# A change to a kernel

A Trainium2 kernel in raw Bass. Each change is traced through the code before it is run; then its result is given, and at the end why.

## The inputs

From the reference program:

~~~python
kernel_name = 'mk_recurrent_d1_jaxref_r4_f56dfe'
_drawn_inputs = setup_inputs
def setup_inputs(seed: int=0):
    np.random.seed(seed)
    _w = jnp.asarray
    def _L0_attn_setup():
        import jax, jax.numpy as jnp
        import numpy as np
        HEADS = 16
        key = jax.random.key(seed)
        ks = jax.random.split(key, 5)
        B, T, D = (2, 512, 512)
        s = 0.02
        return {'x': jax.random.normal(ks[0], (B, T, D), dtype=jnp.float32), 'Wq': jax.random.normal(ks[1], (D, D), dtype=jnp.float32) * s, 'Wk': jax.random.normal(ks[2], (D, D), dtype=jnp.float32) * s, 'Wv': jax.random.normal(ks[3], (D, D), dtype=jnp.float32) * s, 'Wo': jax.random.normal(ks[4], (D, D), dtype=jnp.float32) * s}
    _L0_attn_in = _L0_attn_setup()
    def _L0_ffn_setup():
        import jax, jax.numpy as jnp
        import numpy as np
        LN_EPS = 1e-05
        Q_EPS = 1e-05
        def ternary_quantize(w):
            scale = jnp.mean(jnp.abs(w))
            return jnp.clip(jnp.round(w / (scale + Q_EPS)), -1.0, 1.0)
        def layernorm(x, gamma, beta):
            mu = jnp.mean(x, axis=-1, keepdims=True)
            var = jnp.mean(jnp.square(x - mu), axis=-1, keepdims=True)
            return (x - mu) * jax.lax.rsqrt(var + LN_EPS) * gamma + beta
        key = jax.random.key(seed)
        k_x, k_w = jax.random.split(key)
        B, S, D_IN, D_OUT = (4, 512, 512, 512)
        x = jax.random.normal(k_x, (B, S, D_IN), dtype=jnp.float32)
        std = np.sqrt(2.0 / D_OUT).astype(np.float32)
        weight = jax.random.normal(k_w, (D_OUT, D_IN), dtype=jnp.float32) * std
        bias = jnp.zeros((D_OUT,), dtype=jnp.float32)
        ln_gamma = jnp.ones((D_IN,), dtype=jnp.float32)
        ln_beta = jnp.zeros((D_IN,), dtype=jnp.float32)
        return {'x': x, 'weight': weight, 'bias': bias, 'ln_gamma': ln_gamma, 'ln_beta': ln_beta}
    _L0_ffn_in = _L0_ffn_setup()
    _d = {'L0_attn_x': _L0_attn_in['x'], 'L0_attn_Wq': _L0_attn_in['Wq'], 'L0_attn_Wk': _L0_attn_in['Wk'], 'L0_attn_Wv': _L0_attn_in['Wv'], 'L0_attn_Wo': _L0_attn_in['Wo'], 'L0_ffn_weight': _L0_ffn_in['weight'], 'L0_ffn_bias': _L0_ffn_in['bias'], 'L0_ffn_ln_gamma': _L0_ffn_in['ln_gamma'], 'L0_ffn_ln_beta': _L0_ffn_in['ln_beta']}
    _x0 = _d['L0_attn_x']
    _d['L0_attn_x'] = jax.random.normal(jax.random.fold_in(jax.random.key(seed), 1), (2, 2048, 512), dtype=_x0.dtype)
    del _x0
    return _d
def setup_inputs(seed=0):
    import zlib
    import numpy as np
    out = dict(_drawn_inputs(seed))
    spreads = {'L0_ffn_bias': (0.0, 0.8), 'L0_ffn_ln_gamma': (1.0, 0.6), 'L0_ffn_ln_beta': (0.0, 0.8)}
    factors = {'L0_attn_Wq': 8.0, 'L0_attn_Wk': 8.0}
    for name, (base, spread) in spreads.items():
        noise = np.random.default_rng([zlib.crc32(name.encode()), seed]).standard_normal(out[name].shape)
        drawn = base * np.exp(spread * noise) if base else spread * noise
        out[name] = jnp.asarray(drawn.astype(out[name].dtype))
    for name, factor in factors.items():
        out[name] = (out[name] * factor).astype(out[name].dtype)
    return out
~~~

## The kernel

This version passes the check below. Parts that the changes do not touch are left out, as marked.

~~~python
from contextlib import ExitStack
import concourse.bass as bass
from concourse import mybir
F32 = mybir.dt.float32
F32R = mybir.dt.float32r
BF16 = mybir.dt.bfloat16
F16 = mybir.dt.float16
ACT = mybir.ActivationFunctionType
ALU = mybir.AluOpType
AX = mybir.AxisListType
P = 128
B, T, D, H = 2, 2048, 512, 16
DH = D // H
KT = D // P
HQ = P // DH
NQ = H // HQ
NQUAD = B * NQ
CW = 512
NCH = T // CW
CT = CW // P
NT = T // P
SCALE = float(T) ** -0.5
EPS = 1e-5
BIG = 1e30
STACK = 3 * DH
MROW = STACK
NSTEP = sum(CT * c + CT for c in range(NCH))
STEPS = [(c, j) for c in range(NCH) for j in range(CT * c + CT)]
NPAIR = HQ // 2
START = 8
MAX_END = 36
# ... lines 32 to 45 left out
MAXB = sorted(((max(i for i, _, _ in segs), h, segs, h * NT * CT + slot, step)
               for h in range(HQ) for segs, slot, step in max_banks()), key=lambda m: m[0] // (NT // 2))
NMB = len(MAXB)
NLOW = sum(m[0] < NT // 2 for m in MAXB)
def width(s):
    c, j = STEPS[s]
    return CW - max(0, j - CT * c) * P
def sums_in_pe(j):
    return j > 0 and j % 2 == 0
def max_slots():
    parts = []
    for s, (c, j) in enumerate(STEPS[:MAX_END]):
        for part in range(HQ + 1 + sums_in_pe(j)):
            parts.append((s, part, width(min(s + 1, NSTEP - 1)) if part < HQ else HQ * width(s)))
    whole, past, k, slots = sum(p[2] for p in parts), 0, 0, {}
    for s, part, time in parts:
        past += time
        upto = NMB * past // whole
        slots[s, part] = range(k, upto)
        k = upto
    return slots
SLOTS = max_slots()
def max_share(s):
    mine = [k for (step, _), ks in SLOTS.items() if step == s for k in ks]
    return mine
def ring(s):
    return sum(1 for c, j in STEPS[:s] if j) % 2
def ring_before(s):
    with_ring = [i for i in range(-NSTEP, s) if STEPS[i % NSTEP][1] and ring(i % NSTEP) == ring(s)]
    return with_ring[-1]
def sums_before(s):
    return NPAIR * sum(1 for c, j in STEPS[:s] if j % 2)
NSUM = sums_before(NSTEP)
def build(nc, x, Wq, Wk, Wv, Wo, Wf, bias, gamma, beta, out):
    top = ExitStack()
    with top:
        def sem(name):
            return top.enter_context(nc.semaphore(name))
        def sbuf(stack, name, shape, dt):
            return stack.enter_context(nc.sbuf_tensor(name, shape, dt))
        def psum(stack, name, shape):
            return stack.enter_context(nc.psum_tensor(name, shape, F32))
        q_hi = nc.dram_tensor("q_hi", [B * D, T], F32).ap()
        q_lo = nc.dram_tensor("q_lo", [B * D, T], F32).ap()
        k_hi = nc.dram_tensor("k_hi", [B * D, T], F32).ap()
        k_lo = nc.dram_tensor("k_lo", [B * D, T], F32).ap()
        v_quad = nc.dram_tensor("v_quad", [NQUAD * P, NT * P], F32).ap()
        v_cum = nc.dram_tensor("v_cum", [B * D, T], F32).ap()
        m_rows = nc.dram_tensor("m_rows", [NQUAD * HQ, T], F32).ap()
        gate = nc.dram_tensor("gate", [B * T, D], F32).ap()
        num_t = nc.dram_tensor("num_t", [B * D, T], F32).ap()
        l_rows = nc.dram_tensor("l_rows", [B * H, T], F32).ap()
        r_rows = nc.dram_tensor("r_rows", [B * H, T], F32).ap()
# ... lines 99 to 132 left out
        psW = psT[3]
        pa.close()
        pc = ExitStack()
        Qs = [sbuf(pc, f"Qs{i}", [P, HQ, T], F32R) for i in range(2)]
        Ks = [sbuf(pc, f"Ks{i}", [P, HQ, T], F32R) for i in range(2)]
        Vs = [sbuf(pc, f"Vs{i}", [P, NT, P], F32) for i in range(2)]
        Pb = [[sbuf(pc, f"Pb{i}_{p}", [P, 2, CW], F32) for p in range(NPAIR)] for i in range(2)]
        acc = [[sbuf(pc, f"acc{i}_{p}", [P, 2, CW], F32) for p in range(NPAIR)] for i in range(2)]
        cum = sbuf(pc, "cum", [P, T], F32)
        later = sbuf(pc, "later", [P, T], F16)
        E = sbuf(pc, "E", [P, T], F32)
# ... lines 144 to 158 left out
        psL = psum(pc, "psL", [P, CW])
        pc.close()
        pd = ExitStack()
        wo_s = sbuf(pd, "wo_s", [P, KT, D], F32)
        wo_h = sbuf(pd, "wo_h", [P, KT, D], F32R)
        wo_l = sbuf(pd, "wo_l", [P, KT, D], F32R)
        lr = sbuf(pd, "lr", [P, CW], F32)
        rb = [sbuf(pd, f"rb{i}", [P, KT, CW], F32) for i in range(2)]
        ac = [sbuf(pd, f"ac{i}", [P, KT, CW], F32) for i in range(2)]
        ah = [sbuf(pd, f"ah{i}", [P, KT, CW], F32R) for i in range(2)]
        al = [sbuf(pd, f"al{i}", [P, KT, CW], F32R) for i in range(2)]
        xr = [sbuf(pd, f"xr{i}", [P, CT, D], F32) for i in range(2)]
        gr = [sbuf(pd, f"gr{i}", [P, CT, D], F32) for i in range(2)]
        oo = [sbuf(pd, f"oo{i}", [P, CT, D], F32) for i in range(2)]
# ... lines 173 to 199 left out
        st_out = [sem(f"st_out{i}") for i in range(4)]
# ... lines 201 to 204 left out
        cs_out = [sem(f"cs_out{i}") for i in range(NQ)]
        zb_done = sem("zb_done")
        gs_done = sem("gs_done")
        gs_out = [sem(f"gs_out{i}") for i in range(2)]
# ... lines 209 to 226 left out
        pv_done = sem("pv_done")
# ... lines 228 to 233 left out
        ost_done = sem("ost_done")
        lst_done = sem("lst_done")
        ost_out = [sem(f"ost_out{i}") for i in range(2)]
        lst_out = sem("lst_out")
        wo_in = sem("wo_in")
        wo_done = sem("wo_done")
        lr_in = sem("lr_in")
        lrec_done = sem("lrec_done")
        r_out = sem("r_out")
        r_in = [sem(f"r_in{i}") for i in range(2)]
        d_in = [sem(f"d_in{i}") for i in range(2)]
        mul_done = sem("mul_done")
        ah_done = sem("ah_done")
        al_done = sem("al_done")
        D_full = sem("D_full")
        sg_done = sem("sg_done")
        oo_done = sem("oo_done")
        oo_out = [sem(f"oo_out{i}") for i in range(2)]
        x_v = x.rearrange("b (c j p) d -> (b c) p j d", p=P, j=CT)
        out_v = out.rearrange("b (c j p) d -> (b c) p j d", p=P, j=CT)
        gate_t = gate.rearrange("(n p) d -> n p d", p=P)
        gate_v = gate.rearrange("(n j p) d -> n p j d", p=P, j=CT)
        w_q, w_k, w_v, w_o, w_f = (w.rearrange("(k p) n -> p k n", p=P) for w in (Wq, Wk, Wv, Wo, Wf))
        NTU = 2 * KT
        NPU = 3 * KT + CT
        NCHUNK = B * NCH
        last_step = [STEPS.index((c, CT * c + CT - 1)) for c in range(NCH)]
        credited = [mrow_done, m0_out, P_full, yl_done, yf_done, V_full, vs_out, gs_done, cs_done, zb_done, carry_done, ost_done, lst_done, L_full, mrow_in, pv_done, sum_done, SE_done, NE_done, exp_done, mx_done, sub_done, oo_done, sg_done, E_done,
                    *st_out, *gs_out, *cs_out, *ost_out, lst_out, *oo_out, mul_done]
        block = top.enter_context(nc.Block())
        def phase_a_over(eng):
            for s in range(4):
                eng.wait_ge(st_out[s], START + NCHUNK * 2 * 32)
            eng.wait_ge(vs_out, START + NCHUNK * NQ * 16)
            for m in range(NQ):
                eng.wait_ge(cs_out[m], START + NCHUNK * 16)
            for s in range(2):
                eng.wait_ge(gs_out[s], START + NCHUNK * (CT // 2) * 16)
            eng.wait_ge(carry_done, START + NCHUNK * NQ)
            eng.wait_ge(T_full, KT + NCHUNK * NTU)
            eng.wait_ge(V_full, START + NCHUNK * NQ)
            eng.wait_ge(P_full, START + NCHUNK * NPU)
        def attention_over(eng):
            for s in range(2):
                eng.wait_ge(ost_out[s], START + NQUAD * NCH // 2 * 16)
            eng.wait_ge(L_full, START + NQUAD * NCH)
            eng.wait_ge(NE_done, START + NQUAD * NCH)
            eng.wait_ge(ost_done, START + NQUAD * NCH)
            eng.wait_ge(lst_out, START + NQUAD * NCH * 16)
        def quads(eng, body):
            with eng.Fori(0, NQUAD // 2 - 1) as i:
                body(2 * i, 0, True, True)
                body(2 * i + 1, 1, True, True)
            body(NQUAD - 2, 0, True, False)
            body(NQUAD - 1, 1, False, False)
        @block.sync
        def _(sp):
            sp.dma_start(xt[0][:], w_f).then_inc(xt_in[0], 16)
            sp.dma_start(xt[1][:], w_q).then_inc(xt_in[1], 16)
            for s in credited:
                sp.sem_inc(s, START)
            for k in range(KT):
                sp.dma_start(gam[:, k:k + 1], gamma.rearrange("(k p u) -> k p u", p=P, u=1)[k]).then_inc(bias_in, 16)
                sp.dma_start(bet[:, k:k + 1], beta.rearrange("(k p u) -> k p u", p=P, u=1)[k]).then_inc(bias_in, 16)
            sp.dma_start(bias_b[:], bias.rearrange("(u n) -> u n", u=1).broadcast_to([P, D])).then_inc(bias_in, 16)
            sp.wait_ge(xt_used, 1)
            sp.dma_start(xt[0][:], w_k).then_inc(xt_in[0], 16)
# ... lines 301 to 327 left out
            def load_half(qn, par, half):
                cols = slice(half * T // 2, (half + 1) * T // 2)
                def heads(a):
                    return a[bass.ds(qn * P, P), cols].rearrange("(h d) t -> d h t", d=DH)
                into = (kq_low, kq_high)[half][par]
                for g, (qa, ka) in enumerate(((q_hi, k_hi), (q_lo, k_hi), (q_hi, k_lo))):
                    rows = slice(g * DH, (g + 1) * DH)
                    sp.dma_start(Qs[par][rows, :, cols].bitcast(F32), heads(qa)).then_inc(into, 16)
                    sp.dma_start(Ks[par][rows, :, cols].bitcast(F32), heads(ka)).then_inc(into, 16)
            def load_values(qn, par):
                sp.dma_start(Vs[par][:], v_quad[bass.ds(qn * P, P), :].rearrange("p (j n) -> p j n", n=P)).then_inc(v_in[par], 16)
            def store_maxima(m, par):
                sp.wait_ge(mrow_done, START + 2 * m + 1)
                sp.dma_start(Qs[par][MROW:MROW + 1, :, :].bitcast(F32), mrow[0][:].bitcast(F32)).then_inc(mrow_in, 16)
                sp.wait_ge(mrow_done, START + 2 * m + 2)
                sp.dma_start(m_rows[bass.ds(m * HQ, HQ), :].rearrange("h (i p) -> (h i) p", p=P), mrow[1][:].bitcast(F32)).then_inc(m0_out, 16)
            def chunk_sums(m, c):
                cols = slice(c * CW, (c + 1) * CW)
                sp.wait_ge(SE_done, START + (m - 1) * NCH + c + 1)
                sp.wait_ge(ost_done, START + (m - 1) * NCH + c + 1)
                sp.dma_start(cum[:, cols], v_cum[bass.ds(m * P, P), cols]).then_inc(cum_in[c], 16)
                if c == 0:
                    sp.wait_ge(sub_done, START + m * NCH)
                    sp.dma_start(tot[:], v_cum[bass.ds(m * P, P), T - 1:T],
                                 allow_slow_non_contiguous=True).then_inc(cum_in[c], 16)
                sp.wait_ge(lst_done, START + (m - 1) * NCH + c + 1)
                sp.wait_ge(m0_out, START + (m + 1) * 16)
                for h in range(HQ):
                    sp.dma_start(E[h * DH:(h + 1) * DH, cols],
                                 m_rows[bass.ds(m * HQ + h, 1), cols].broadcast_to([DH, CW])).then_inc(e_in[c], 16)
            def store_chunk(qn, c):
                cols = slice(c * CW, (c + 1) * CW)
                sp.wait_ge(ost_done, START + qn * NCH + c + 1).then_inc(sp_waited, 1)
                sp.dma_start(num_t[bass.ds(qn * P, P), cols], ost[c % 2][:]).then_inc(ost_out[c % 2], 16)
                sp.wait_ge(lst_done, START + qn * NCH + c + 1).then_inc(sp_waited, 1)
                sp.dma_start(l_rows[bass.ds(qn * HQ, HQ), cols], lst[::DH, :]).then_inc(lst_out, 16)
            for half in range(2):
                load_half(0, 0, half)
# ... lines 366 to 369 left out
            store_maxima(0, 0)
            for c in range(NCH - 1):
                chunk_sums(0, c)
            def quad(qn, par, more, load):
                chunk_sums(qn, NCH - 1)
                for c in range(NCH - 1):
                    store_chunk(qn, c)
                if load:
                    sp.wait_ge(pv_done, START + qn * NSTEP + STEPS.index((NCH - 1, NT // 2)))
                    load_half(qn + 2, par, 0)
                if more:
                    store_maxima(qn + 1, 1 - par)
                    for c in range(NCH - 1):
                        chunk_sums(qn + 1, c)
                store_chunk(qn, NCH - 1)
                if load:
                    sp.wait_ge(pv_done, START + (qn + 1) * NSTEP)
                    load_half(qn + 2, par, 1)
                    load_values(qn + 2, par)
            quads(sp, quad)
            attention_over(sp)
            sp.dma_start(wo_s[:], w_o).then_inc(wo_in, 16)
            sp.dma_start(lr[:], l_rows.rearrange("r (a w) -> (r a) w", w=CW)).then_inc(lr_in, 16)
            sp.wait_ge(lrec_done, 1)
            sp.dma_start(r_rows.rearrange("r (a w) -> (r a) w", w=CW), lr[:]).then_inc(r_out, 16)
            sp.wait_ge(r_out, 16)
            with sp.Fori(0, B) as b:
                for c in range(NCH):
                    n = b * NCH + c
                    for l in ((0, 1) if c == 0 else (c + 1,) if c < NCH - 1 else ()):
                        sp.wait_ge(mul_done, START + (b * NCH + l - 1) * KT)
                        for k in range(KT):
                            for h in range(HQ):
                                sp.dma_start(rb[l % 2][h * DH:(h + 1) * DH, k, :],
                                             r_rows[bass.ds(b * H + k * HQ + h, 1), l * CW:(l + 1) * CW].broadcast_to([DH, CW])).then_inc(r_in[l % 2], 16)
                    sp.wait_ge(oo_done, START + (n + 1) * CT)
                    sp.dma_start(out_v[n], oo[c % 2][:]).then_inc(oo_out[c % 2], 16)
            for s in range(2):
                sp.wait_ge(oo_out[s], START + NCHUNK // 2 * 16)
        @block.gpsimd
        def _(pool):
# ... lines 411 to 413 left out
            g.memset(mhalf[:], -0.5).then_inc(const_a, 1)
            pool.wait_ge(const_a, 3)
            g.affine_select(out=ident[:], in_=ones[:], compare_op=ALU.is_equal, fill=0.0, base=0,
                            pattern=[[1, P]], channel_multiplier=-1).then_inc(const_a, 1)
            pool.wait_ge(const_a, 4)
            with pool.Fori(0, B) as b:
                for c in range(NCH):
# ... lines 421 to 452 left out
            def quad(qn, par, more, load):
                for s, (c, j) in enumerate(STEPS):
                    o = max(0, j - CT * c) * P
                    step = qn * NSTEP + s
                    if j == (1 if c == 0 else 3):
                        k = qn * NCH + c
                        cols = slice(c * CW, (c + 1) * CW)
                        pool.wait_ge(sub_done, START + k + 1)
                        pool.wait_ge(E_done, START + k + 1)
                        g.tensor_tensor(cum[:, cols], cum[:, cols], E[:, cols], ALU.mult).then_inc(SE_done, 1)
                        pool.wait_ge(SE_done, START + k + 1)
                        g.tensor_tensor(E[:, cols], later[:, cols], E[:, cols], ALU.mult).then_inc(NE_done, 1)
                    if j % 2:
                        if j == 1:
                            pool.wait_ge(pv_done, START + step)
                        for p in range(NPAIR):
                            pool.wait_ge(exp_done, START + step * NPAIR + p + 1)
                            pool.wait_ge(sum_done, START + qn * NSUM + sums_before(s) + p - (1 if j > 1 else 0))
                            g.tensor_tensor(acc[c % 2][p][:, :, o:], acc[c % 2][p][:, :, o:], Pb[ring(s)][p][:, :, o:], ALU.add).then_inc(sum_done, 1)
            quads(pool, quad)
            attention_over(pool)
            with pool.Fori(0, B) as b:
                for c in range(NCH):
                    n = b * NCH + c
                    pool.wait_ge(d_in[c % 2], (b * 2 + c // 2 + 1) * 48)
                    pool.wait_ge(r_in[c % 2], (b * 2 + c // 2 + 1) * H * 16)
                    for k in range(KT):
                        g.tensor_tensor(ac[c % 2][:, k, :], ac[c % 2][:, k, :], rb[c % 2][:, k, :], ALU.mult).then_inc(mul_done, 1)
        @block.scalar
        def _(act):
            a = nc.scalar
            for k in range(KT):
                act.wait_ge(T_full, k + 1)
                a.copy(wf_t[:, k, :], psT[k % 2][:]).then_inc(wf_done, 1)
            act.wait_ge(bias_in, (2 * KT + 1) * 16)
            with act.Fori(0, B) as b:
                for c in range(NCH):
                    n = b * NCH + c
                    Xh = xh[(c + 1) % 2]
                    def x_high(m, X, k):
                        act.wait_ge(T_full, KT + m * NTU + k + 1)
                        a.copy(X[:, k, :], psT[k % 2][:]).then_inc(xh_done, 1)
                    def y_whole(m, k):
                        act.wait_ge(T_full, KT + m * NTU + KT + k + 1)
                        act.wait_ge(yl_done, START + m * KT + max(0, k - 1))
                        a.activation(yf[k % 2][:], psT[k % 2][:], ACT.Identity, bias=bet[:, k:k + 1],
                                     scale=gam[:, k:k + 1]).then_inc(yf_done, 1)
# ... lines 500 to 523 left out
            def max_rows(m):
                for i in range(2):
                    act.wait_ge(M_full, m * (NMB + 2) + NMB + i + 1)
                    act.wait_ge((mrow_in, m0_out)[i], START + m * 16)
                    a.copy(mrow[i][:], psM[i][0:HQ * NT, 0:P]).then_inc(mrow_done, 1)
            max_rows(0)
            def quad(qn, par, more, load):
                for s, (c, j) in enumerate(STEPS):
                    o = max(0, j - CT * c) * P
                    step = qn * NSTEP + s
                    if j == 0:
                        W = acc[c % 2]
                        act.wait_ge(L_full, START + qn * NCH + c - 1)
                    else:
                        W = Pb[ring(s)]
                        before = ring_before(s)
                        act.wait_ge(pv_done, START + qn * NSTEP + before + 1)
                        if STEPS[before % NSTEP][1] % 2:
                            act.wait_ge(sum_done, START + qn * NSUM + (sums_before(before + 1) if before >= 0 else 0))
                    for p in range(NPAIR):
                        act.wait_ge(S_full, step * NPAIR + p + 1)
                        a.activation(W[p][:, :, o:], psS[p][:, :, o:], ACT.Exp, scale=SCALE).then_inc(exp_done, 1)
                    if j == (0 if c == 0 else 2):
                        act.wait_ge(e_in[c], (qn + 1) * HQ * 16)
                        cols = slice(c * CW, (c + 1) * CW)
                        a.activation(E[:, cols], E[:, cols], ACT.Exp, scale=SCALE).then_inc(E_done, 1)
                        act.wait_ge(cum_in[c], (qn + 1) * (32 if c == 0 else 16))
                        a.activation(cum[:, cols], cum[:, cols], ACT.Identity, bias=tot[:, 0:1], scale=-1.0).then_inc(sub_done, 1)
                    if s == MAX_END + 1 and more:
                        max_rows(qn + 1)
            quads(act, quad)
            attention_over(act)
            with act.Fori(0, B) as b:
                for c in range(NCH):
                    n = b * NCH + c
                    act.wait_ge(oo_done, START + (n - 1) * CT)
                    act.dma_start(ac[c % 2][:], num_t[bass.ds(b * D, D), c * CW:(c + 1) * CW].rearrange("(k p) w -> p k w", p=P)).then_inc(d_in[c % 2], 16)
                    act.dma_start(xr[c % 2][:], x_v[n]).then_inc(d_in[c % 2], 16)
                    act.dma_start(gr[c % 2][:], gate_v[n]).then_inc(d_in[c % 2], 16)
                    for k in range(KT):
                        act.wait_ge(mul_done, START + n * KT + k + 1)
                        a.copy(ah[c % 2][:, k, :], ac[c % 2][:, k, :]).then_inc(ah_done, 1)
        @block.vector
        def _(dve):
            v = nc.vector
            dve.wait_ge(xt_in[0], 16)
            v.tensor_reduce(wabs[:], xt[0][:], AX.XY, ALU.add, apply_absolute_value=True).then_inc(wabs_done, 1)
            dve.wait_ge(wtot_done, 1)
            v.tensor_scalar(wsc[:, 0:1], psW[:, 0:1], 1.0 / (D * D), EPS, ALU.mult, ALU.add).then_inc(wprep, 1)
            dve.wait_ge(wprep, 1)
            v.tensor_scalar(wsc[:, 1:2], wsc[:, 0:1], 0.5, None, ALU.mult).then_inc(wprep, 1)
            v.tensor_scalar(wsc[:, 2:3], wsc[:, 0:1], -0.5, None, ALU.mult).then_inc(wprep, 1)
            dve.wait_ge(wprep, 3)
            v.tensor_scalar(zn[:], xt[0][:], wsc[:, 2:3], None, ALU.is_lt).then_inc(wprep, 1)
# ... lines 578 to 609 left out
                    def norm(m, l, i):
                        if i == 0:
                            dve.wait_ge(xt_in[l % 2], (3 + 2 * b + l // 2) * 16)
                            layernorm(m, 0, xt[l % 2], xn, xt_used, KT + m * NTU)
                        else:
                            dve.wait_ge(xt_used, 4 + m + 1)
                            layernorm(m, 1, xn, zn, zn_done, KT + m * NTU)
                    def x_low(m, l, k):
                        dve.wait_ge(xh_done, m * KT + k + 1)
                        v.tensor_tensor(xl[l % 2][:, k, :], psT[k % 2][:], xh[l % 2][:, k, :].bitcast(F32), ALU.subtract).then_inc(xl_done, 1)
                    def y_parts(m, l, k):
                        dve.wait_ge(yf_done, START + m * KT + k + 1)
                        v.tensor_copy(yh[l % 2][:, k, :], yf[k % 2][:]).then_inc(yh_done, 1)
                        dve.wait_ge(yh_done, m * KT + k + 1)
                        v.tensor_tensor(yl[l % 2][:, k, :], yf[k % 2][:], yh[l % 2][:, k, :].bitcast(F32), ALU.subtract).then_inc(yl_done, 1)
                    def low(k):
                        dve.wait_ge(hi_done, n * 2 * NQ + k + 1)
                        v.tensor_tensor(st_lo[k % 4][:], psP[k % 4][:], st_hi[k % 4][:].bitcast(F32), ALU.subtract).then_inc(lo_done, 1)
# ... lines 628 to 666 left out
            def maxima(m, banks):
                flat = mx[:].rearrange("p a b -> p (a b)")
                for k in banks:
                    _, _, segs, first, step = MAXB[k]
                    w, ns = segs[0][2], len(segs)
                    dve.wait_ge(M_full, m * (NMB + 2) + k + 1)
                    v.tensor_reduce(flat[:, first:first + step * (ns - 1) + 1:step],
                                    psM[k % 2][:, 0:ns * w].rearrange("p (a b) -> p a b", a=ns), AX.X, ALU.max).then_inc(mx_done, 1)
            def row_maxima(m):
                dve.wait_ge(mx_done, START + (m + 1) * NMB)
                v.tensor_reduce(mred[:], mx[:], AX.X, ALU.max).then_inc(mred_done, 1)
                dve.wait_ge(mred_done, 2 * m + 1)
                v.tensor_tensor(mmax[:], mred[:], zrow[:].rearrange("p a b -> p (a b)"), ALU.max).then_inc(mred_done, 1)
                dve.wait_ge(mred_done, 2 * m + 2)
                v.tensor_scalar(mneg[:, 0:HQ * NT], mmax[:], -1.0, None, ALU.mult).then_inc(mneg_done, 1)
                v.tensor_scalar(mneg[:, HQ * NT:], mmax[:], 0.0, -1.0, ALU.max, ALU.mult).then_inc(mneg_done, 1)
            maxima(0, range(NMB))
            row_maxima(0)
            def quad(qn, par, more, load):
                def numerators(c):
                    k = qn * NCH + c
                    dve.wait_ge(pv_done, START + qn * NSTEP + last_step[c] + 1)
                    dve.wait_ge(SE_done, START + k + 1)
                    dve.wait_ge(ost_out[c % 2], START + (qn * (NCH // 2) + c // 2) * 16)
                    v.tensor_tensor(ost[c % 2][:], psO[:], cum[:, c * CW:(c + 1) * CW], ALU.add).then_inc(ost_done, 1)
                def denominators(c):
                    k = qn * NCH + c
                    dve.wait_ge(L_full, START + k + 1)
                    dve.wait_ge(NE_done, START + k + 1)
                    dve.wait_ge(lst_out, START + k * 16)
                    v.tensor_tensor(lst[:], psL[:], E[:, c * CW:(c + 1) * CW], ALU.add).then_inc(lst_done, 1)
                for s, (c, j) in enumerate(STEPS):
                    if j == 0 and c > 0:
                        numerators(c - 1)
                    if j == 1 and c > 0:
                        denominators(c - 1)
                    if more:
                        maxima(qn + 1, max_share(s))
                    if s == MAX_END and more:
                        row_maxima(qn + 1)
                numerators(NCH - 1)
                denominators(NCH - 1)
            quads(dve, quad)
            attention_over(dve)
            dve.wait_ge(lr_in, 16)
            v.reciprocal(lr[:], lr[:]).then_inc(lrec_done, 1)
            dve.wait_ge(wo_in, 16)
            v.tensor_copy(wo_h[:], wo_s[:]).then_inc(wo_done, 1)
            dve.wait_ge(wo_done, 1)
            v.tensor_tensor(wo_l[:], wo_s[:], wo_h[:].bitcast(F32), ALU.subtract).then_inc(wo_done, 1)
            with dve.Fori(0, B) as b:
                for c in range(NCH):
                    n = b * NCH + c
                    for k in range(KT):
                        dve.wait_ge(ah_done, n * KT + k + 1)
                        v.tensor_tensor(al[c % 2][:, k, :], ac[c % 2][:, k, :], ah[c % 2][:, k, :].bitcast(F32), ALU.subtract).then_inc(al_done, 1)
                    dve.wait_ge(d_in[c % 2], (b * 2 + c // 2 + 1) * 48)
                    dve.wait_ge(oo_out[c % 2], START + (b * 2 + c // 2) * 16)
                    for j in range(CT):
                        dve.wait_ge(D_full, n * CT + j + 1)
                        v.tensor_tensor(sg[j % 2][:], psD[4 * (c % 2) + j][:], gr[c % 2][:, j, :], ALU.mult).then_inc(sg_done, 1)
                        dve.wait_ge(sg_done, START + n * CT + j + 1)
                        v.tensor_tensor(oo[c % 2][:, j, :], sg[j % 2][:], xr[c % 2][:, j, :], ALU.add).then_inc(oo_done, 1)
        @block.tensor
        def _(pe):
            t = nc.tensor
            pe.wait_ge(const_a, 4)
            pe.wait_ge(wabs_done, 1)
            t.matmul(psW[:, 0:1], ones[:], wabs[:], start=True, stop=True).then_inc(wtot_done, 1)
            pe.wait_ge(tern_done, KT)
            for k in range(KT):
# ... lines 738 to 743 left out
            with pe.Fori(0, B) as b:
                for c in range(NCH):
                    n = b * NCH + c
                    X, XL, Y, YL = xh[c % 2], xl[c % 2], yh[c % 2], yl[c % 2]
                    def transposes(bank, src, at, full):
                        for j in range(CT):
                            ins = t.transpose(psT[bank][:, j * P:(j + 1) * P], src[:, j, at * P:(at + 1) * P], ident[:])
                        ins.then_inc(full, 1)
                    def turn_x(m, k):
                        pe.wait_ge(xt_used, 4 + m + 1)
                        if k < 2:
                            pe.wait_ge(yf_done, START + m * KT + k - 1)
                        else:
                            pe.wait_ge(xl_done, m * KT + k - 1)
                        transposes(k % 2, xn, k, T_full)
                    def turn_z(m, k):
                        pe.wait_ge(zn_done, m + 1)
                        if k < 2:
                            pe.wait_ge(xl_done, m * KT + KT - 1 + k)
                        else:
                            pe.wait_ge(yf_done, START + m * KT + k - 1)
                        transposes(k % 2, zn, k, T_full)
# ... lines 766 to 812 left out
            def max_scores(m, par, banks):
                Q, K = Qs[par], Ks[par]
# ... lines 815 to 832 left out
            def max_turn(m):
                for i in range(2):
                    pe.wait_ge(mneg_done, 2 * m + i + 1).then_inc(pe_waited, 1)
                    t.transpose(psM[i][0:HQ * NT, 0:P], mneg[:, i * HQ * NT:(i + 1) * HQ * NT].bitcast(F32), ident[:]).then_inc(M_full, 1)
            max_scores(0, 0, range(NMB))
            max_turn(0)
            def quad(qn, par, more, load):
                Q, K, V = Qs[par], Ks[par], Vs[par]
# ... lines 841 to 854 left out
                def values(s, between):
# ... lines 856 to 859 left out
                    W = acc[c % 2] if j == 0 else Pb[ring(s)]
# ... lines 861 to 877 left out
                def row_sums(c):
                    pe.wait_ge(sum_done, START + qn * NSUM + sums_before(last_step[c] + 1))
                    for h in range(HQ):
                        ins = t.matmul(psL[h * DH:(h + 1) * DH, :], ones[:, 0:DH], acc[c % 2][h // 2][:, h % 2, :],
                                       start=False, stop=True, skip_group_check=True)
                    ins.then_inc(L_full, 1)
# ... lines 884 to 888 left out
                    def between(part):
                        if more:
                            max_scores(qn + 1, 1 - par, SLOTS.get((s, part), ()))
# ... lines 892 to 899 left out
                        max_turn(qn + 1)
                row_sums(NCH - 1)
            quads(pe, quad)
            attention_over(pe)
            pe.wait_ge(wo_done, 2)
            with pe.Fori(0, B) as b:
                for c in range(NCH):
                    n = b * NCH + c
                    A, L, out_banks = ah[c % 2], al[c % 2], psD[4 * (c % 2):4 * (c % 2) + 4]
                    for j in range(CT):
                        pe.wait_ge(sg_done, START + (n - 2) * CT + j + 1)
                        for k in range(KT):
                            if j == 0:
                                pe.wait_ge(ah_done, n * KT + k + 1)
                            for w in (wo_h, wo_l):
                                t.matmul(out_banks[j][:], A[:, k, j * P:(j + 1) * P], w[:, k, :],
                                         start=(k == 0 and w is wo_h), stop=False)
                    pe.wait_ge(al_done, (n + 1) * KT)
                    for j in range(CT):
                        for k in range(KT):
                            ins = t.matmul(out_banks[j][:], L[:, k, j * P:(j + 1) * P], wo_h[:, k, :],
                                           start=False, stop=(k == KT - 1))
                        ins.then_inc(D_full, 1)
_INS = ["L0_attn_x", "L0_attn_Wq", "L0_attn_Wk", "L0_attn_Wv", "L0_attn_Wo", "L0_ffn_weight", "L0_ffn_bias",
        "L0_ffn_ln_gamma", "L0_ffn_ln_beta"]
def kernel(**inputs):
# ... lines 926 to 930 left out
    for name in _INS:
        a = np.ascontiguousarray(inputs[name])
        arrays[f"in_{name}"] = a
        args.append(nc.dram_tensor(f"in_{name}", a.shape, mybir.dt.from_np(a.dtype), kind="ExternalInput").ap())
    out = nc.dram_tensor("out_0", (B, T, D), F32, kind="ExternalOutput").ap()
# ... lines 936 to 939 left out
~~~

## The check

Each version is built for the chip and then run in the instruction-level simulator with its race detector on. The run must end, and the outputs must be finite and agree with the reference within bounds. A version can fail by a data race, a semaphore race, a deadlock, NaN or inf, wrong values, a read of memory that it has not written, or a refusal by the build. The simulator fills memory that was never written with NaN and refuses most reads of bytes that still belong to an earlier tile.

## Change 1, to the kernel above

~~~diff
--- before.py
+++ after.py
@@ -133,9 +133,11 @@
         psW = psT[3]
         pa.close()
         pc = ExitStack()
-        Qs = [sbuf(pc, f"Qs{i}", [P, HQ, T], F32R) for i in range(2)]
-        Ks = [sbuf(pc, f"Ks{i}", [P, HQ, T], F32R) for i in range(2)]
-        Vs = [sbuf(pc, f"Vs{i}", [P, NT, P], F32) for i in range(2)]
+        Qs, Ks, Vs = [], [], []
+        for i in range(2):
+            Qs.append(sbuf(pc, f"Qs{i}", [P, HQ, T], F32R))
+            Ks.append(sbuf(pc, f"Ks{i}", [P, HQ, T], F32R))
+            Vs.append(sbuf(pc, f"Vs{i}", [P, NT, P], F32))
         Pb = [[sbuf(pc, f"Pb{i}_{p}", [P, 2, CW], F32) for p in range(NPAIR)] for i in range(2)]
         acc = [[sbuf(pc, f"acc{i}_{p}", [P, 2, CW], F32) for p in range(NPAIR)] for i in range(2)]
         cum = sbuf(pc, "cum", [P, T], F32)
@@ -159,14 +161,18 @@
         psL = psum(pc, "psL", [P, CW])
         pc.close()
         pd = ExitStack()
-        wo_s = sbuf(pd, "wo_s", [P, KT, D], F32)
+        lr = sbuf(pd, "lr", [P, H * T // P], F32)
         wo_h = sbuf(pd, "wo_h", [P, KT, D], F32R)
         wo_l = sbuf(pd, "wo_l", [P, KT, D], F32R)
-        lr = sbuf(pd, "lr", [P, CW], F32)
+        ac = [sbuf(pd, f"ac{i}", [P, KT, CW], F32) for i in range(2)]
         rb = [sbuf(pd, f"rb{i}", [P, KT, CW], F32) for i in range(2)]
-        ac = [sbuf(pd, f"ac{i}", [P, KT, CW], F32) for i in range(2)]
-        ah = [sbuf(pd, f"ah{i}", [P, KT, CW], F32R) for i in range(2)]
-        al = [sbuf(pd, f"al{i}", [P, KT, CW], F32R) for i in range(2)]
+        ah = [sbuf(pd, "ah0", [P, KT, CW], F32R)]
+        al = [sbuf(pd, "al0", [P, KT, CW], F32R)]
+        wo_s = rb[1]
+        ac += [sbuf(pd, f"ac{i}", [P, KT, CW], F32) for i in range(2, NCH)]
+        rb += [sbuf(pd, f"rb{i}", [P, KT, CW], F32) for i in range(2, NCH)]
+        ah.append(sbuf(pd, "ah1", [P, KT, CW], F32R))
+        al.append(sbuf(pd, "al1", [P, KT, CW], F32R))
         xr = [sbuf(pd, f"xr{i}", [P, CT, D], F32) for i in range(2)]
         gr = [sbuf(pd, f"gr{i}", [P, CT, D], F32) for i in range(2)]
         oo = [sbuf(pd, f"oo{i}", [P, CT, D], F32) for i in range(2)]
@@ -240,8 +246,9 @@
         lr_in = sem("lr_in")
         lrec_done = sem("lrec_done")
         r_out = sem("r_out")
-        r_in = [sem(f"r_in{i}") for i in range(2)]
-        d_in = [sem(f"d_in{i}") for i in range(2)]
+        r_in = [sem(f"r_in{i}") for i in range(NCH)]
+        ac_in = [sem(f"ac_in{i}") for i in range(NCH)]
+        xg_in = [sem(f"xg_in{i}") for i in range(2)]
         mul_done = sem("mul_done")
         ah_done = sem("ah_done")
         al_done = sem("al_done")
@@ -259,7 +266,7 @@
         NCHUNK = B * NCH
         last_step = [STEPS.index((c, CT * c + CT - 1)) for c in range(NCH)]
         credited = [mrow_done, m0_out, P_full, yl_done, yf_done, V_full, vs_out, gs_done, cs_done, zb_done, carry_done, ost_done, lst_done, L_full, mrow_in, pv_done, sum_done, SE_done, NE_done, exp_done, mx_done, sub_done, oo_done, sg_done, E_done,
-                    *st_out, *gs_out, *cs_out, *ost_out, lst_out, *oo_out, mul_done]
+                    *st_out, *gs_out, *cs_out, *ost_out, lst_out, *oo_out, mul_done, al_done, D_full]
         block = top.enter_context(nc.Block())
         def phase_a_over(eng):
             for s in range(4):
@@ -286,6 +293,12 @@
                 body(2 * i + 1, 1, True, True)
             body(NQUAD - 2, 0, True, False)
             body(NQUAD - 1, 1, False, False)
+        def numerators(b, c):
+            return num_t[bass.ds(b * D, D), c * CW:(c + 1) * CW].rearrange("(k p) w -> p k w", p=P)
+        def batches(eng, body):
+            with eng.Fori(0, B - 1) as b:
+                body(b, True)
+            body(B - 1, False)
         @block.sync
         def _(sp):
             sp.dma_start(xt[0][:], w_f).then_inc(xt_in[0], 16)
@@ -370,10 +383,37 @@
             store_maxima(0, 0)
             for c in range(NCH - 1):
                 chunk_sums(0, c)
+            def denominators(b):
+                sp.dma_start(lr[:], l_rows[bass.ds(b * H, H), :].rearrange("r (a w) -> (r a) w", w=H * T // P)).then_inc(lr_in, 16)
+            def reciprocals(b):
+                sp.wait_ge(lrec_done, b + 1)
+                sp.dma_start(r_rows[bass.ds(b * H, H), :].rearrange("r (a w) -> (r a) w", w=H * T // P), lr[:]).then_inc(r_out, 16)
+                sp.wait_ge(r_out, (b + 1) * 16)
+            def spread(b, c):
+                for k in range(KT):
+                    for h in range(HQ):
+                        sp.dma_start(rb[c][h * DH:(h + 1) * DH, k, :],
+                                     r_rows[bass.ds(b * H + k * HQ + h, 1), c * CW:(c + 1) * CW].broadcast_to([DH, CW])).then_inc(r_in[c], 16)
             def quad(qn, par, more, load):
                 chunk_sums(qn, NCH - 1)
-                for c in range(NCH - 1):
-                    store_chunk(qn, c)
+                if not more:
+                    sp.wait_ge(pv_done, START + (NQUAD - 1) * NSTEP)
+                    sp.wait_ge(lst_out, START + NQ * NCH * 16)
+                    denominators(0)
+                    sp.dma_start(wo_s[:], w_o).then_inc(wo_in, 16)
+                store_chunk(qn, 0)
+                if not more:
+                    reciprocals(0)
+                    for i in range(2):
+                        sp.wait_ge(ost_out[i], START + NQ * NCH // 2 * 16)
+                        sp.dma_start(ac[i][:], numerators(0, i)).then_inc(ac_in[i], 16)
+                store_chunk(qn, 1)
+                if not more:
+                    spread(0, 0)
+                store_chunk(qn, 2)
+                if not more:
+                    sp.wait_ge(wo_done, 2)
+                    spread(0, 1)
                 if load:
                     sp.wait_ge(pv_done, START + qn * NSTEP + STEPS.index((NCH - 1, NT // 2)))
                     load_half(qn + 2, par, 0)
@@ -388,22 +428,21 @@
                     load_values(qn + 2, par)
             quads(sp, quad)
             attention_over(sp)
-            sp.dma_start(wo_s[:], w_o).then_inc(wo_in, 16)
-            sp.dma_start(lr[:], l_rows.rearrange("r (a w) -> (r a) w", w=CW)).then_inc(lr_in, 16)
-            sp.wait_ge(lrec_done, 1)
-            sp.dma_start(r_rows.rearrange("r (a w) -> (r a) w", w=CW), lr[:]).then_inc(r_out, 16)
-            sp.wait_ge(r_out, 16)
-            with sp.Fori(0, B) as b:
+            sp.dma_start(ac[2][:], numerators(0, 2)).then_inc(ac_in[2], 16)
+            spread(0, 2)
+            def batch(b, more):
+                if more:
+                    denominators(b + 1)
                 for c in range(NCH):
                     n = b * NCH + c
-                    for l in ((0, 1) if c == 0 else (c + 1,) if c < NCH - 1 else ()):
-                        sp.wait_ge(mul_done, START + (b * NCH + l - 1) * KT)
-                        for k in range(KT):
-                            for h in range(HQ):
-                                sp.dma_start(rb[l % 2][h * DH:(h + 1) * DH, k, :],
-                                             r_rows[bass.ds(b * H + k * HQ + h, 1), l * CW:(l + 1) * CW].broadcast_to([DH, CW])).then_inc(r_in[l % 2], 16)
+                    if c == 0 or more:
+                        if c == 1:
+                            reciprocals(b + 1)
+                        sp.wait_ge(mul_done, START + n * KT)
+                        spread(b if c == 0 else b + 1, (c - 1) % NCH)
                     sp.wait_ge(oo_done, START + (n + 1) * CT)
                     sp.dma_start(out_v[n], oo[c % 2][:]).then_inc(oo_out[c % 2], 16)
+            batches(sp, batch)
             for s in range(2):
                 sp.wait_ge(oo_out[s], START + NCHUNK // 2 * 16)
         @block.gpsimd
@@ -470,14 +509,12 @@
                             pool.wait_ge(sum_done, START + qn * NSUM + sums_before(s) + p - (1 if j > 1 else 0))
                             g.tensor_tensor(acc[c % 2][p][:, :, o:], acc[c % 2][p][:, :, o:], Pb[ring(s)][p][:, :, o:], ALU.add).then_inc(sum_done, 1)
             quads(pool, quad)
-            attention_over(pool)
             with pool.Fori(0, B) as b:
                 for c in range(NCH):
-                    n = b * NCH + c
-                    pool.wait_ge(d_in[c % 2], (b * 2 + c // 2 + 1) * 48)
-                    pool.wait_ge(r_in[c % 2], (b * 2 + c // 2 + 1) * H * 16)
+                    pool.wait_ge(ac_in[c], (b + 1) * 16)
+                    pool.wait_ge(r_in[c], (b + 1) * H * 16)
                     for k in range(KT):
-                        g.tensor_tensor(ac[c % 2][:, k, :], ac[c % 2][:, k, :], rb[c % 2][:, k, :], ALU.mult).then_inc(mul_done, 1)
+                        g.tensor_tensor(ac[c][:, k, :], ac[c][:, k, :], rb[c][:, k, :], ALU.mult).then_inc(mul_done, 1)
         @block.scalar
         def _(act):
             a = nc.scalar
@@ -552,17 +589,30 @@
                     if s == MAX_END + 1 and more:
                         max_rows(qn + 1)
             quads(act, quad)
+            def high(n, c):
+                act.wait_ge(D_full, START + (n - 1) * CT)
+                for k in range(KT):
+                    act.wait_ge(mul_done, START + n * KT + k + 1)
+                    a.copy(ah[c % 2][:, k, :], ac[c][:, k, :]).then_inc(ah_done, 1)
+            def load_xg(n, c):
+                act.dma_start(xr[c % 2][:], x_v[n]).then_inc(xg_in[c % 2], 16)
+                act.dma_start(gr[c % 2][:], gate_v[n]).then_inc(xg_in[c % 2], 16)
+            high(0, 0)
             attention_over(act)
-            with act.Fori(0, B) as b:
+            load_xg(0, 0)
+            def batch(b, more):
                 for c in range(NCH):
                     n = b * NCH + c
-                    act.wait_ge(oo_done, START + (n - 1) * CT)
-                    act.dma_start(ac[c % 2][:], num_t[bass.ds(b * D, D), c * CW:(c + 1) * CW].rearrange("(k p) w -> p k w", p=P)).then_inc(d_in[c % 2], 16)
-                    act.dma_start(xr[c % 2][:], x_v[n]).then_inc(d_in[c % 2], 16)
-                    act.dma_start(gr[c % 2][:], gate_v[n]).then_inc(d_in[c % 2], 16)
-                    for k in range(KT):
-                        act.wait_ge(mul_done, START + n * KT + k + 1)
-                        a.copy(ah[c % 2][:, k, :], ac[c % 2][:, k, :]).then_inc(ah_done, 1)
+                    follows = more or c < NCH - 1
+                    if follows:
+                        high(n + 1, (c + 1) % NCH)
+                    if c == 0 or more:
+                        act.wait_ge(al_done, START + n * KT)
+                        act.dma_start(ac[(c - 1) % NCH][:], numerators(b if c == 0 else b + 1, (c - 1) % NCH)).then_inc(ac_in[(c - 1) % NCH], 16)
+                    if follows:
+                        act.wait_ge(oo_done, START + n * CT)
+                        load_xg(n + 1, (c + 1) % NCH)
+            batches(act, batch)
         @block.vector
         def _(dve):
             v = nc.vector
@@ -680,6 +730,9 @@
                 dve.wait_ge(mred_done, 2 * m + 2)
                 v.tensor_scalar(mneg[:, 0:HQ * NT], mmax[:], -1.0, None, ALU.mult).then_inc(mneg_done, 1)
                 v.tensor_scalar(mneg[:, HQ * NT:], mmax[:], 0.0, -1.0, ALU.max, ALU.mult).then_inc(mneg_done, 1)
+            def reciprocals(b):
+                dve.wait_ge(lr_in, (b + 1) * 16)
+                v.reciprocal(lr[:], lr[:]).then_inc(lrec_done, 1)
             maxima(0, range(NMB))
             row_maxima(0)
             def quad(qn, par, more, load):
@@ -700,6 +753,12 @@
                         numerators(c - 1)
                     if j == 1 and c > 0:
                         denominators(c - 1)
+                        if c == 1 and not more:
+                            reciprocals(0)
+                            dve.wait_ge(wo_in, 16)
+                            v.tensor_copy(wo_h[:], wo_s[:]).then_inc(wo_done, 1)
+                            dve.wait_ge(wo_done, 1)
+                            v.tensor_tensor(wo_l[:], wo_s[:], wo_h[:].bitcast(F32), ALU.subtract).then_inc(wo_done, 1)
                     if more:
                         maxima(qn + 1, max_share(s))
                     if s == MAX_END and more:
@@ -707,26 +766,26 @@
                 numerators(NCH - 1)
                 denominators(NCH - 1)
             quads(dve, quad)
-            attention_over(dve)
-            dve.wait_ge(lr_in, 16)
-            v.reciprocal(lr[:], lr[:]).then_inc(lrec_done, 1)
-            dve.wait_ge(wo_in, 16)
-            v.tensor_copy(wo_h[:], wo_s[:]).then_inc(wo_done, 1)
-            dve.wait_ge(wo_done, 1)
-            v.tensor_tensor(wo_l[:], wo_s[:], wo_h[:].bitcast(F32), ALU.subtract).then_inc(wo_done, 1)
-            with dve.Fori(0, B) as b:
+            def low(n, c):
+                for k in range(KT):
+                    dve.wait_ge(ah_done, n * KT + k + 1)
+                    v.tensor_tensor(al[c % 2][:, k, :], ac[c][:, k, :], ah[c % 2][:, k, :].bitcast(F32), ALU.subtract).then_inc(al_done, 1)
+            low(0, 0)
+            def batch(b, more):
+                if more:
+                    reciprocals(b + 1)
                 for c in range(NCH):
                     n = b * NCH + c
-                    for k in range(KT):
-                        dve.wait_ge(ah_done, n * KT + k + 1)
-                        v.tensor_tensor(al[c % 2][:, k, :], ac[c % 2][:, k, :], ah[c % 2][:, k, :].bitcast(F32), ALU.subtract).then_inc(al_done, 1)
-                    dve.wait_ge(d_in[c % 2], (b * 2 + c // 2 + 1) * 48)
+                    if more or c < NCH - 1:
+                        low(n + 1, (c + 1) % NCH)
+                    dve.wait_ge(xg_in[c % 2], (b * 2 + c // 2 + 1) * 32)
                     dve.wait_ge(oo_out[c % 2], START + (b * 2 + c // 2) * 16)
                     for j in range(CT):
-                        dve.wait_ge(D_full, n * CT + j + 1)
+                        dve.wait_ge(D_full, START + n * CT + j + 1)
                         v.tensor_tensor(sg[j % 2][:], psD[4 * (c % 2) + j][:], gr[c % 2][:, j, :], ALU.mult).then_inc(sg_done, 1)
                         dve.wait_ge(sg_done, START + n * CT + j + 1)
                         v.tensor_tensor(oo[c % 2][:, j, :], sg[j % 2][:], xr[c % 2][:, j, :], ALU.add).then_inc(oo_done, 1)
+            batches(dve, batch)
         @block.tensor
         def _(pe):
             t = nc.tensor
@@ -900,7 +959,8 @@
                         max_turn(qn + 1)
                 row_sums(NCH - 1)
             quads(pe, quad)
-            attention_over(pe)
+            pe.wait_ge(ost_done, START + NQUAD * NCH)
+            pe.wait_ge(lst_done, START + NQUAD * NCH)
             pe.wait_ge(wo_done, 2)
             with pe.Fori(0, B) as b:
                 for c in range(NCH):
~~~

### Trace

1. The diff, hunk by hunk.
- Attention SBUF: `Qs`, `Ks`, `Vs` are allocated interleaved per parity instead of list by list.
- Projection SBUF: `lr` shrinks to 256 columns and comes first; `ac` and `rb` grow to four each; `wo_s = rb[1]`; `ah0`, `al0` come before `ac2`, `ac3`, `rb2`, `rb3`, `ah1`, `al1`.
- Semaphores: `d_in` is replaced by `ac_in[4]` and `xg_in[2]`; `r_in` goes to 4.
- `credited` gains `al_done` and `D_full`.
- New helpers `numerators(b, c)` and `batches`.
- sync: in the last quad it loads `lr`, `wo_s`, `ac0`, `ac1` and spreads `rb0`, `rb1`; then a peeled batch loop.
- gpsimd: `attention_over` is dropped, with buffers and semaphores per chunk.
- scalar: `high` runs one chunk ahead; `ac` reloads and x/gate loads are reordered.
- vector: reciprocals and the Wo split move into quad 7; `low` runs one chunk ahead; `D_full` wait is offset.
- tensor: `attention_over` becomes waits on `ost_done` and `lst_done`. No other tensor line changes.

2. Layout. HQ=4, T=2048, so `Qs` and `Ks` are 32 KiB and `Vs` 8 KiB. Relative to the phase base: Qs0 0-32, Ks0 32-64, Vs0 64-72, Qs1 72-104, Ks1 104-136, Vs1 136-144. Projection: lr 0-1, wo_h 1-9, wo_l 9-17, ac0 17-25, ac1 25-33, rb0 33-41, rb1/wo_s 41-49, ah0 49-57, al0 57-65, ac2 65-73, ac3 73-81, rb2 81-89, rb3 89-97, ah1 97-105, al1 105-113, then xr, gr, oo up to 161. Both phases start at the same base, going by the printed closes. The new set adds 32+8 KiB against the old one minus wo_s (8) and 3 of lr; it ends about where acc begins, inside the attention footprint, so space is no concern.

3. Does an early write hit live quad 7 data? Quad 7 uses parity 1, from 72 KiB up. Early writes are lr, wo_s, wo_h, wo_l, ac0, ac1, rb0, rb1, ah0, al0, all below 65. Their former owner is quad 6, and sync first executes `sp.wait_ge(pv_done, START + (NQUAD - 1) * NSTEP)`, i.e. 8+280: every value matmul of quad 6. The same kind of threshold gates the reload of `Qs[par]` by `load_half(qn + 2, par, 1)`. ac2 crosses into Qs1, but its load follows `attention_over(sp)`. Nothing collides there.

4. DRAM reads in quad 7. `denominators(0)` reads l_rows 0..15, written by quads 0..3, 16 stores. `lst_out` ≥ 8+256. Can later stores fill the count? The vector engine waits `lst_out` ≥ START + k*16 before refilling `lst`, so store k+1 is issued only after store k has landed; the count is serial. `numerators(0, i)` waits `ost_out[i]` ≥ 8+128, eight stores per parity, serial in the same way. Both hold.

5. Could quad 7 deadlock? The vector engine at (c=1, j=1) does `denominators(0)` first, then waits `lr_in` 16 and `wo_in` 16. Sync issues those after `chunk_sums(7, 3)`, which needs ost_done and lst_done at 8+28, reached at the end of quad 6. `store_chunk(7, 0)` needs counts reached just before the reciprocal. `reciprocals(0)` needs lrec_done 1. No cycle appears.

6. `wo_s` aliases rb1. `spread(0, 1)` overwrites it after `sp.wait_ge(wo_done, 2)`, the increment of the last reader. Closed by that line.

7. rb reuse. For batch 0, c=1: wait mul_done ≥ 8+4, then `spread(1, 0)`; chunk 0's four products are exactly 8+4. For c=0 of batch 1: wait 8+16, then rb3 of chunk 3. Each `r_in[c]` gets 16 DMAs of 16 = 256 = H*16 per batch, and the second batch's start follows the pool's wait on the first. `lr` is rewritten only after `sp.wait_ge(r_out, 16)`. All consistent.

8. ac reuse. Scalar at n waits `al_done` ≥ START + n*KT, then reloads the buffer of chunk n-1. With the credit of 8, `low(n-1)` brings al_done to 8+4n. That matches, and `low` itself waits on ah_done, so the scalar read is over too.

9. ah and al reuse. `high(n)` waits D_full ≥ START+(n-1)*4, which is the end of chunk n-2, the previous user of that parity. The vector waits on D_full were rewritten to `START + n * CT + j + 1`. D_full is consistent among its consumers.

10. The other newly credited semaphore is `al_done`. Its consumers are scalar (offset by START) and tensor. The tensor block still reads:
`pe.wait_ge(al_done, (n + 1) * KT)`
The diff's tensor hunk touches only the lines before `pe.wait_ge(wo_done, 2)`. Question: what does this wait now guarantee? Sync did `sem_inc(al_done, 8)` at the start of the kernel. For n=0 the threshold is 4, already met at 8. For n=1 it is 8, met by the credit alone. For n=2 it is 12, which only says `low(0)` is done. For n=7 it is 32, i.e. six chunks of low. The tensor engine is released two chunks early on every trip.

11. Does another line order the access? The next instructions read `L[:, k, j * P:(j + 1) * P]` with L = `al[0]`, written by the vector engine's `low(0, 0)`. Before them, the tensor engine waits on ost_done and lst_done at 8+32, wo_done 2, sg_done (credited, free for n=0) and ah_done. On the vector engine `low(0, 0)` comes after `denominators(3)` of quad 7, whose increment is lst_done 8+32, so that count precedes low. ah_done comes from the scalar copies, which also precede low. None of them follows any write of al0. The 32 matmuls on `A` in between give time, not order. For n=1, ah_done again precedes `low(1)`, and sg_done at 8+(1-2)*4+j+1 is at most 8. For n=2, sg_done reaches chunk 0 only; on the vector engine `low(1)` precedes the `sg` of chunk 0, but `low(2)` comes after it, so al0's second write is unordered as well.

12. Could it be a semaphore race instead? The credit long precedes any `low` increment, so thresholds 4 and 8 are met by the credit alone; later increments all come from one in-order engine. The fault is in the bytes of al, a read unordered with its write. If the read came first it would pick up old Ks0 bytes, but the missing order exists on every schedule.

13. Remaining places. PSUM for the projection: final ost_done and lst_done cover psO and psL; the last exp precedes the last value matmuls. xr and gr load after `attention_over(act)`, and oo is written after xg_in. Lines of `scores` and `values` are left out.

14. Weighing. The early loads, the aliasing and the ring arithmetic hold. One fault is certain on every schedule: `al_done` is credited with 8 while the tensor wait stays at `(n + 1) * KT`, so the tensor read of `al[0]` is unordered with the vector write. The forecast is that the race detector reports a data race on al; wrong values could only follow behind it.

Verdict before the run: it fails with a data race (chance of passing: 3 in 100).

### Result

The version failed with a data race.

~~~text
RaceCondition: Single-core race (core 0)
READ(al0) without proper synchronization with prior op WRITE(al0) which is DVE instruction #1700, but this READ is only synchronized with DVE instructions through #1699.
Prior Instruction I-7891 : DVE TensorTensor wait:S[ah_done]>=1 out=[dt.float32r@al0_set:[[2048, 128], [1, 512]]] in=[dt.float32@ac0_set:[[2048, 128], [1, 512]], dt.float32@ah0_set:[[2048, 128], [1, 512]]] op=AluOpType.subtract  update:S[al_done]++1
Current Instruction I-15111 :  PE Matmult wait:S[al_done]>=R[PE_tmp_15108] out=[dt.float32@psD0_set:[[512, 128], [1, 512]]] in=[dt.float32r@wo_h_set:[[2048, 128], [1, 512]], dt.float32r@al0_set:[[2048, 128], [1, 128]]] start_tensor_calc=False stop_tensor_calc=False tile_size=(128, 128) tile_position=(0, 0) 
~~~

## Trying a fix

Steps 10 and 11 found this. The message's READ of `al0` is the tensor engine's matmul with `wo_h`; the WRITE, DVE instruction #1700, is `low(0, 0)`. The register wait on `al_done` lacks the credit of 8. The repair must add `START` there.

~~~diff
--- before.py
+++ after.py
@@ -975,5 +975,5 @@
                                 t.matmul(out_banks[j][:], A[:, k, j * P:(j + 1) * P], w[:, k, :],
                                          start=(k == 0 and w is wo_h), stop=False)
-                    pe.wait_ge(al_done, (n + 1) * KT)
+                    pe.wait_ge(al_done, START + (n + 1) * KT)
                     for j in range(CT):
                         for k in range(KT):
~~~

With the credit added, chunk n waits for 8 + 4(n + 1), exactly the last subtraction of `low` for that chunk; the final threshold is 40 and the total is 8 + 32. `low(n + 1)` precedes the drain of chunk n, so no cycle appears. Reuse of `ah` and `al` through `D_full` now also covers the vector reads and writes. The remaining risk is a fault in the early loads or in left-out lines that this race hid. Chance of passing: 88 in 100.

The patched version passed the check.

The run confirms that the one offset removes the race and that no second fault lay behind it in the simulator; the patched version was not run on a chip. The patch cures the fault: each threshold is reached at that chunk's last subtraction, so it adds no more order than the matmuls behind it need together. It gives up none of the early loads or the run-ahead of `low`. No other printed wait on `al_done` or `D_full` needs mending.

## Why change 1 failed

The deciding rule comes from the code: a threshold on a credited semaphore must include the credit. Before the change `al_done` started at 0, so `(n + 1) * KT` counted subtractions alone and protected `al`. The Trainium skill's overview page says that the engines run in parallel and synchronize only through semaphores, so a chip could multiply stale `al` bytes too (not run).

The trace in hindsight. The forecast was right. Step 10 decided it, and step 11 ruled out the other waits as cover.

Two steps hold a false detail. Step 2 says "adds 32+8 KiB" and "3 of lr": two more `ac` and two more `rb` add 32 KiB, while `wo_s` saves 8 and `lr` goes from 2 KiB to 1, saving 1, so the net growth is 23 KiB. Step 12 says "old Ks0 bytes": by step 2's own offsets `al0` is 57-65 and Ks0 ends at 64, so its last KiB lies over Vs0.

Step 9 also missed a consequence: in change 1 the `D_full` that `high(2)` waits for did not follow `low(0)`, so the rewrite of `ah[0]` was unordered with the vector engine's read of it; the same patch closes this. The patched version, with only this wait altered, supports the closures of steps 3 to 9. Step 2's common base rests on left-out lines.

To carry over. When a semaphore is newly given a starting credit, list every wait on it in all engines, including blocks the diff leaves alone, and check that each threshold has the credit added.
